# A change to a kernel

A Trainium2 kernel in raw Bass. Each change is traced through the code before it is run; then its result is given, and at the end why.

## The inputs

From the reference program:

~~~python
kernel_name = 'mk_adj_ffn_d2_adj_r2_e361f4'
~~~

The reference program's inputs, by name, type and shape:

~~~text
x: float32 [4096, 128]
adj: int32 [4096, 4096]
L0_gnn_Wq: float32 [128, 128]
L0_gnn_Wk: float32 [128, 128]
L0_ffn_ln_w: float32 [128]
L0_ffn_ln_b: float32 [128]
L0_ffn_W: float32 [128, 128]
L0_ffn_b: float32 [128]
L1_gnn_Wq: float32 [128, 128]
L1_gnn_bq: float32 [128]
L1_gnn_Wk: float32 [128, 128]
L1_gnn_bk: float32 [128]
L1_gnn_Wv: float32 [128, 128]
L1_gnn_bv: float32 [128]
L1_ffn_W1: float32 [128, 512]
L1_ffn_b1: float32 [512]
L1_ffn_Wg: float32 [512, 8]
L1_ffn_bg: float32 [8]
L1_ffn_Wd: float32 [8, 512, 128]
L1_ffn_bd: float32 [8, 128]
~~~

## The kernel

This version passes the check below. Parts that the changes do not touch are left out, as marked.

~~~python
from contextlib import ExitStack
import concourse.bass as bass
from concourse import mybir
F32 = mybir.dt.float32
F16 = mybir.dt.float16
BF16 = mybir.dt.bfloat16
I32 = mybir.dt.int32
ALU = mybir.AluOpType
ACT = mybir.ActivationFunctionType
AX = mybir.AxisListType
ds = bass.ds
P = 128
N = 4096
D = 128
T = N // P
CHUNK = 512
CHUNKS = N // CHUNK
TPC = CHUNK // P
STEPS = T // 2
ADJ = 4
STEPS_KERNEL = 30
HID = 512
HC = HID // P
E = 8
LN_EPS = 1e-5
COS_EPS = 1e-4
X_PARTS = 4
UNIT = 64.0
SHIFT = 3.5
S_MAX = 7.25
# ... lines 31 to 41 stand in the diff
BLANKS = 8
EARLY = {"ident": D, "wkq_t": 2 * D}
LATE = {"center": D, "unaug": D + 1, "unaug_t": D, "w_ffn_t": D, "wq1": D, "wk1": D, "wv1_t": D, "w1": HID, "lnw": 1,
        "lnb": 1, "bq1": 1, "b1": HC, "wg": HC * E, "bg": TPC * E, "ranks": TPC * E}
ROWS = {"last_row": D, "b_ffn": D, "bv1": D}
class Core:
    def __init__(self, nc, ctx, io):
        self.nc, self.ctx, self.io = nc, ctx, io
    def sb(self, name, shape, dt=F32, ctx=None):
        return (ctx or self.ctx).enter_context(self.nc.sbuf_tensor(name, shape, dt))
# ... lines 52 to 78 left out
def prefetch(k, sp, adj, adj_in):
    for m in range(ADJ):
        sp.dma_start(adj[m][:], k.io["adj_t"][m:m + 1]).then_inc(adj_in[m], 16)
# ... lines 82 to 92 left out
def invert_rows(k, s, pool, g):
# ... lines 94 to 99 left out
    nc.gpsimd.tensor_tensor(padded, var, k.eps[:], ALU.add).then_inc(s["inverting"], 1)
# ... lines 101 to 107 left out
def normalise_a(k, adj, adj_in):
    nc, io = k.nc, k.io
    with ExitStack() as ctx:
# ... lines 111 to 123 left out
        x_stats = row_stats(k, "ax_", ctx)
        block = ctx.enter_context(nc.Block())
        @block.sync
        def _(sp):
            x = io["x"].rearrange("(t p) d -> p t d", p=P)
            for i in range(X_PARTS):
                part = slice(T // X_PARTS * i, T // X_PARTS * (i + 1))
                sp.dma_start(k.x[:, part, :], x[:, part, :]).then_inc(x_in[i], 16)
                if i == 0:
                    sp.dma_start(k.early[:], io["early"]).then_inc(early_in, 16)
            for to, of in ((k.late[:], io["late"]), (k.rows[:], io["rows"]), (k.wd[:], io["wd"])):
                sp.dma_start(to, of).then_inc(k.late_in, 16)
            sp.dma_start(k.bd[0:1, :], io["bd"].rearrange("e d -> (e d)").unsqueeze(0)).then_inc(k.late_in, 16)
            prefetch(k, sp, adj, adj_in)
        @block.vector
        def _(dve):
# ... lines 140 to 157 left out
            def normalise(g, b):
                if past(g, 2):
                    dve.wait_ge(s["ft_ready"], g - 1)
                    dve.wait_ge(s["rows_hi"], g - 1)
                    dve.wait_ge(s["rows_lo"], g - 1)
                dve.wait_ge(x_stats["inverting"], 3 * g + 3)
                for t in range(TPC):
                    last = normalised(k, f[b][:, t, :], g, t)
                last.then_inc(s["f_ready"], 1)
# ... lines 167 to 218 left out
        def _(act):
# ... lines 220 to 234 left out
            def slot(i, b):
# ... lines 236 to 239 left out
                if has(i, 0):
                    act.wait_ge(s["ft_ready"], i + 1)
# ... lines 242 to 246 left out
        def _(pe):
            pe.wait_ge(early_in, 16)
            def keys_queries(g, b):
                pe.wait_ge(s["f_ready"], g + 1)
# ... lines 251 to 254 left out
                last.then_inc(s["ft_ready"], 1)
# ... lines 256 to 262 left out
            def turn(g):
# ... lines 264 to 266 left out
                for t in range(TPC):
                    for w in range(2):
                        last = nc.tensor.transpose(p_t[:, w, P * t:P * t + P], unit[:, 2 * t + w, :], k.ident[:])
# ... lines 270 to 276 left out
def attention(k, tag, adj, adj_in, adj_rows=None):
    nc = k.nc
    is_a = tag == "a_"
    RING = 4
# ... lines 281 to 285 left out
    with ExitStack() as ctx:
        prob = [k.sb(f"{tag}prob{i}", [P, 2 * CHUNK], F32, ctx) for i in range(RING)]
        hi = [k.sb(f"{tag}hi{i}", [P, 2 * CHUNK], F16, ctx) for i in range(RING)]
        lo = [k.sb(f"{tag}lo{i}", [P, 2 * CHUNK], F16, ctx) for i in range(RING)]
        gathered = k.sb(tag + "gathered", [P, CHUNK], F32, ctx)
        small = k.sb(tag + "small", [P, 6, TPC], F32, ctx)
        rows = k.sb(tag + "rows", [P, 4, TPC, D], F32, ctx)
        p_s = [k.ps(f"{tag}p_s{i}", [P, 2 * CHUNK], ctx) for i in range(2)]
        p_o = [k.ps(f"{tag}p_o{i}", [P, CHUNK], ctx) for i in range(2)]
        p_r = k.ps(tag + "p_r", [P, 2, 512], ctx)
        names = ("s_ready", "exp_ready", "masked", "hi_ready", "lo_ready", "lo_pool_ready", "o_ready", "gathered_ready",
                 "r_ready", "post", "row_part", "x_done", *(("split", "split_bd") if is_a else ("elu_exp",)))
# ... lines 298 to 304 stand in the diff
        def wait_split(eng, f, st):
            if st == POOL_STEP:
                eng.wait_ge(s["lo_pool_ready"], f + 1)
# ... lines 308 to 312 left out
        r_row = [p_r[:, t // 2, 129 * (t % 2):129 * (t % 2) + D] for t in range(TPC)]
        den = p_r[:, :, 0:258].rearrange("p b (t e) -> p b t e", e=129)[:, :, :, D]
        @block.sync
        def _(sp):
            def chunk(c, first):
                for q in range(CHUNKS):
                    m = CHUNKS * c + q
                    if first and q < ADJ:
                        continue
                    sp.wait_ge(s["masked"], 2 * (m - ADJ) + 2)
                    sp.dma_start(adj[q % ADJ][:], adj_dram[ds(m, 1)]).then_inc(adj_in[q % ADJ], 16)
            peeled(sp, CHUNKS, chunk)
            if not is_a:
                experts.sync(sp)
# ... lines 327 to 392 left out
        def _(act):
            def exps(f, st):
                act.wait_ge(s["s_ready"], 4 * f + st + 1)
                if exists(f - 1):
                    wait_split(act, f - 1, st)
                nc.scalar.activation(prob[st][:], p_s[st % 2][:], ACT.Exp,
                                     bias=0.0 if is_a else k.shift[:, 0:1],
                                     scale=1.0 / UNIT ** 2 if is_a else k.g_unit[:, 0:1]).then_inc(s["exp_ready"], 1)
            def highs(f, st):
                act.wait_ge(s["masked"], 4 * f + st + 1)
                wait_used(act, f, st)
                nc.scalar.copy(hi[st][:], prob[st][:]).then_inc(s["hi_ready"], 1)
            def elu(c):
                act.wait_ge(s["row_part"], c + 1)
                nc.scalar.activation(rows[:, 2], rows[:, 1], ACT.Exp).then_inc(s["elu_exp"], 1)
# ... lines 408 to 474 left out
        def _(dve):
            def mask(c, q, st):
# ... lines 477 to 480 left out
                nc.vector.scalar_tensor_tensor(prob[st][:], adj[transfer % ADJ][:, st % 2, :], 0.0, prob[st][:],
                                               ALU.is_gt, ALU.mult).then_inc(s["masked"], 1)
            def lows(f, st):
# ... lines 484 to 487 left out
                nc.vector.tensor_tensor(lo[st][:], prob[st][:], hi[st][:], ALU.subtract).then_inc(s["lo_ready"], 1)
            def leave(c, par):
# ... lines 490 to 492 left out
                nc.vector.tensor_copy(gathered[:], p_o[par][:]).then_inc(s["gathered_ready"], 1)
            def tile(c, t):
                return k.x[:, ds(TPC * c + t, 1), :]
            def finish_a(c, part):
# ... lines 497 to 502 left out
                elif part == 1:
                    dve.wait_ge(s["row_part"], 7 * c + 2)
                    nc.vector.tensor_scalar(w, empty, 0.5, 0.5, ALU.mult, ALU.add).then_inc(s["row_part"], 1)
# ... lines 506 to 509 left out
                elif part == 3:
                    dve.wait_ge(s["row_part"], 7 * c + 5)
                    nc.vector.tensor_scalar(x_factor, w_rstd, 1.0, None, ALU.add).then_inc(s["row_part"], 1)
# ... lines 513 to 531 left out
            def finish_b(c, part):
# ... lines 533 to 555 left out
                elif part == 7:
                    dve.wait_ge(s["elu_exp"], c + 1)
                    nc.vector.scalar_tensor_tensor(total, att, 0.0, expo, ALU.max, ALU.add).then_inc(s["x_done"], 1)
                elif part == 8:
                    dve.wait_ge(s["x_done"], 5 * c + 4)
                    nc.vector.scalar_tensor_tensor(x, total, -1.0, x, ALU.add, ALU.add).then_inc(s["x_done"], 1)
# ... lines 562 to 590 left out
def prepare_weights(k):
    nc = k.nc
    with ExitStack() as ctx:
# ... lines 594 to 598 left out
        own, every = (k.sb("w_" + n, [P, 4], F32, ctx) for n in ("own", "every"))
# ... lines 600 to 605 left out
        wg = k.wg[:]
# ... lines 607 to 609 left out
        def _(dve):
# ... lines 611 to 613 left out
            nc.vector.tensor_reduce(own[:, 2:3], wg, AX.X, ALU.max, apply_absolute_value=True).then_inc(s["owned"], 1)
            nc.vector.tensor_reduce(own[:, 3:4], k.w1[:], AX.X, ALU.max, apply_absolute_value=True).then_inc(s["owned"], 1)
            nc.vector.tensor_scalar(bound[:, 1, :], k.b1[:], -1.0, None, ALU.mult).then_inc(s["bounds"], 1)
            nc.vector.tensor_reduce(own[:, 1:2], wd, AX.X, ALU.max, apply_absolute_value=True).then_inc(s["owned"], 1)
# ... lines 618 to 621 left out
            nc.vector.tensor_tensor(bound[:, 0, :], bound[:, 0, :], bound[:, 1, :], ALU.add).then_inc(s["bounds"], 1)
            dve.wait_ge(s["bounds"], 3)
            nc.vector.tensor_reduce(own[:, 0:1], bound[:, 0, :], AX.X, ALU.max).then_inc(s["owned"], 1)
            dve.wait_ge(s["first"], 4)
            nc.vector.tensor_scalar(k.w_ffn[:], p_w[:], D ** 0.5, None, ALU.mult)
            nc.vector.tensor_tensor(row[:, 0, :], p_bias[0:1, :], k.b_ffn[0:1, :], ALU.add).then_inc(s["bias"], 1)
# ... lines 628 to 663 left out
        def _(act):
# ... lines 665 to 667 left out
            nc.scalar.activation(bound[:, 0, :], p_b[:, 0:HC], ACT.Sqrt, scale=float(D)).then_inc(s["rooted"], 1)
        @block.gpsimd
        def _(pool):
            pool.wait_ge(s["owned"], 4)
            nc.gpsimd.partition_all_reduce(every[:], own[:], P, bass.bass_isa.ReduceOp.max).then_inc(s["all_ready"], 1)
        @block.tensor
        def _(pe):
            pe.wait_ge(k.late_in, LOADED)
            pe.wait_ge(s["scaled"], 1)
            nc.tensor.matmul(p_w[:], k.center[:], scaled[:], start=True, stop=True).then_inc(s["first"], 1)
            nc.tensor.matmul(p_bias[0:1, :], k.lnb[:], k.w_ffn_t[:], start=True, stop=True).then_inc(s["first"], 1)
            nc.tensor.matmul(p_qk[:], k.wq1[:], k.wk1[:], start=True, stop=True).then_inc(s["first"], 1)
            nc.tensor.matmul(p_bq[0:1, :], k.bq1[:], k.wk1[:], start=True, stop=True).then_inc(s["first"], 1)
# ... lines 681 to 689 left out
def recurrence(k, x_stats):
# ... lines 691 to 694 left out
    DVE_TILES, POOL_TILES = (2, 3) * (G // 2), (1,) * G
    act_groups = [g for g in range(G) if DVE_TILES[g] + POOL_TILES[g] < TPC]
    UNIT_LAG, LEAVE_LAG = 4, 6
    with ExitStack() as ctx:
# ... lines 699 to 713 left out
        def _(sp):
            sp.dma_start(k.bd_parts[0:3, :], k.bd_three[:].rearrange("o i d -> o (i d)")).then_inc(k.blanked, 16)
            rows = k.sorted.rearrange("(n p) w -> p n w", p=P)
# ... lines 717 to 722 left out
        def _(pe):
            def start(m):
                pe.wait_ge(s["start_ready"], m + 1)
                if m >= YB:
                    pe.wait_ge(s["h_ready"], m - YB + 1)
                nc.tensor.matmul(p_y[m % YB][:], k.ident[:], z_unit[m][:], start=True, stop=True).then_inc(s["y_ready"], 1)
# ... lines 729 to 739 left out
            def linear(n, g):
                pe.wait_ge(s["zt_ready"], n + 1)
                pe.wait_ge(s["h_ready"], n + G - YB + 1)
# ... lines 743 to 759 left out
        def _(act):
# ... lines 761 to 763 left out
            def silus(n, g):
                act.wait_ge(s["h_ready"], n + 1)
# ... lines 766 to 789 left out
        def _(dve):
# ... lines 791 to 794 left out
            def add_tanh(n, g):
                dve.wait_ge(s["tanh_ready"], n + 1)
                nc.vector.scalar_tensor_tensor(h[g % R][:], tanh[g % R][:], 0.01, p_y[g % YB][:], ALU.mult, ALU.add)\
                    .then_inc(s["h_ready"], 1)
# ... lines 799 to 803 left out
            def unit(n, g):
                dve.wait_ge(s["rstd_ready"], n + 1)
                own = DVE_TILES[g]
                nc.vector.tensor_tensor(tiles(z_unit[g])[:, 0:own, :], tiles(z[g])[:, 0:own, :],
                                        stat[g][:, 1, 0:own].unsqueeze(2).broadcast_to([P, own, D]), ALU.mult).then_inc(s["unit_ready"], 1)
# ... lines 809 to 823 left out
            for g in range(G):
                dve.wait_ge(s["y_ready"], ITEMS + g + 1)
                xr = k.x[:, TPC * g:TPC * g + TPC, :]
                nc.vector.tensor_tensor(xr, xr, tiles(p_y[g % YB]), ALU.add).then_inc(s["h_ready"], 1)
                dve.wait_ge(s["h_ready"], ITEMS + g + 1)
                measure_rows(k, x_stats, g)
        @block.gpsimd
        def _(pool):
            def rstds(n, g):
                pool.wait_ge(s["measured"], n + 1)
                nc.gpsimd.tensor_tensor(stat[g][:, 0, :].rearrange("p (a b) -> p a b", b=2), parts[g][:, :, 2:6:3],
                                        k.eps_sum[:].rearrange("p (a b) -> p a b", b=2), ALU.add).then_inc(s["padded"], 1)
# ... lines 836 to 838 left out
            def unit(n, g):
                pool.wait_ge(s["rstd_ready"], n + 1)
                own = slice(DVE_TILES[g], DVE_TILES[g] + POOL_TILES[g])
# ... lines 842 to 849 left out
def normalise_b(k, x_stats, adj, adj_in):
    nc = k.nc
    with ExitStack() as ctx:
# ... lines 853 to 870 left out
        def _(dve):
            for i in range(2):
                nc.vector.memset(f[i][:, :, D - 1:D], 1.0).then_inc(s["preset"], 1)
            def slot(i, b):
                if has(i, 0):
                    if past(i, 2):
                        dve.wait_ge(s["ft_ready"], i - 1)
                        dve.wait_ge(s["rows_hi"], i - 1)
                        dve.wait_ge(s["rows_lo"], i - 1)
                    dve.wait_ge(x_stats["inverting"], 3 * i + 3)
                    for t in range(TPC):
                        last = normalised(k, f[b][:, t, 0:D - 1], i, t, D - 1)
                    last.then_inc(s["f_ready"], 1)
# ... lines 884 to 911 left out
        def _(act):
            def slot(i, b):
                if has(i, 0):
                    act.wait_ge(s["ft_ready"], i + 1)
# ... lines 916 to 929 left out
        def _(pe):
            pe.wait_ge(s["preset"], 2)
            def slot(i, b):
                if has(i, 0):
                    pe.wait_ge(s["f_ready"], i + 1)
# ... lines 935 to 938 left out
                    last.then_inc(s["ft_ready"], 1)
# ... lines 940 to 1019 left out
def row_maxima(k):
    nc = k.nc
    LIFT = 384.0
    with ExitStack() as ctx:
# ... lines 1024 to 1030 left out
        p_s = k.ps("m_p_s", [P, 2 * CHUNK], ctx)
# ... lines 1032 to 1041 left out
        def _(sp):
            with sp.If(wide(sp)):
                with sp.Fori(0, TRANSFERS) as m:
                    sp.wait_ge(s["adj_free"], 2 * m + 1)
                    sp.dma_start(adj[:], k.io["adj_t"][ds(m, 1)]).then_inc(s["adj_in"], 16)
# ... lines 1047 to 1069 left out
        def _(act):
            with act.If(wide(act)):
                act.wait_ge(s["lift_set"], 1)
                nc.scalar.activation(lifted[:, 0:1], lift[:], ACT.Identity).then_inc(s["s_free"], 1)
                with act.Fori(0, CHUNKS) as c:
                    with act.Fori(0, STEPS) as st:
# ... lines 1076 to 1078 left out
                        nc.scalar.activation(lifted[:], p_s[:], ACT.Identity, bias=lift[:, 0:1]).then_inc(s["s_free"], 1)
# ... lines 1080 to 1082 left out
        def _(dve):
            with dve.If(wide(dve)):
# ... lines 1085 to 1087 left out
                with dve.Fori(0, CHUNKS) as c:
                    nc.vector.memset(run[:], 0.0).then_inc(s["run_step"], 1)
                    with dve.Fori(0, STEPS // 2) as q:
                        for half in range(2):
# ... lines 1092 to 1095 left out
                            nc.vector.scalar_tensor_tensor(masked[:], adj[:, half, :], 0.0, lifted[:], ALU.is_gt,
# ... lines 1097 to 1106 left out
                    nc.vector.tensor_scalar(top[:, 1, :], top[:, 0, :], -LIFT, -1.0, ALU.add, ALU.mult)\
                        .then_inc(s["top_step"], 1)
                    dve.wait_ge(s["top_step"], 4 * c + 2)
                    nc.vector.scalar_tensor_tensor(top[:, 2, :], top[:, 0, :], 0.0, top[:, 1, :], ALU.is_gt,
# ... lines 1111 to 1114 left out
                    nc.vector.tensor_copy(unit[:, :, D - 1], top[:, 2, :]).then_inc(s["unit_ready"], 1)
                    dve.wait_ge(s["q_hi"], c + 1)
                    nc.vector.tensor_tensor(k.mov_lo[:, ds(CHUNK * c, CHUNK)], p_q[:], k.mov_hi[:, ds(CHUNK * c, CHUNK)],
                                            ALU.subtract)
# ... lines 1119 to 1125 stand in the diff
        room = ADJ * 4 * CHUNK // width
        self.pack = [flat[:, width * c:width * c + width].rearrange("p (t w) -> p t w", w=ROW) for c in range(room)]
        self.pack += [k.sb(f"x_pack{c}", [P, TPC, ROW], F32, ctx) for c in range(room, CHUNKS)]
        self.f_hi = [k.mov_hi[:, CHUNK * i:CHUNK * i + CHUNK] for i in range(2)]
        self.f_lo = [k.mov_lo[:, CHUNK * i:CHUNK * i + CHUNK] for i in range(2)]
        self.hid = [[prob[2 * i + h // 2][:, CHUNK * (h % 2):CHUNK * (h % 2) + CHUNK] for h in range(HC)] for i in range(2)]
        self.hid_hi, self.hid_lo = ([[m[:, CHUNK * (HC * i + h):CHUNK * (HC * i + h + 1)] for h in range(HC)] for i in range(2)]
                                    for m in (k.sta_hi, k.sta_lo))
        self.logit = k.sb("x_logit", [P, TPC, E], F32, ctx)
        self.shifted = [k.sb(f"x_shifted{i}", [P, TPC, E], F32, ctx) for i in range(2)]
        self.expo = k.sb("x_expo", [P, TPC, E], F32, ctx)
        self.chosen = k.sb("x_chosen", [P, 2, TPC, E], F32, ctx)
        self.one_hot = [k.sb(f"x_one_hot{i}", [P, TPC, E], BF16, ctx) for i in range(2)]
        self.red = k.sb("x_red", [P, 5, TPC], F32, ctx)
        self.place = k.sb("x_place", [P, 2, TPC, E], F32, ctx)
# ... lines 1141 to 1162 stand in the diff
        self.sent = [k.sem(f"x_sent{i}", ctx) for i in range(SETS)]
        self.got_in = [k.sem(f"x_got_in{i}", ctx) for i in range(self.RING)]
        self.stored = [k.sem(f"x_stored{i}", ctx) for i in range(2)]
    def stored_by(self, q):
        return 16 * sum(SPANS[q % 2:q + 1:2])
    def sync(self, sp):
        k, s, ring = self.k, self.s, self.RING
        for q in range(GROUPS):
# ... lines 1171 to 1177 stand in the diff
            for t in range(SPANS[q]):
                j = STARTS[q] + t
                row = sp.value_load(self.routed[0:1, j:j + 1], min_val=0, max_val=E * REGION)
                sp.dma_start(self.got[q % ring][:, t, :], k.sorted[ds(row, P), :]).then_inc(self.got_in[q % ring], 16)
    def got_by(self, q):
        return 16 * sum(SPANS[q % self.RING:q + 1:self.RING])
    def first_rows(self, pe, steps):
        k, s, nc = self.k, self.s, self.k.nc
        pe.wait_ge(s["f_ready"], 1)
        for t in range(TPC):
            last = nc.tensor.transpose(self.p_ft[0][:, P * t:P * t + P], self.pack[0][:, t, 0:D], k.ident[:])
        last.then_inc(s["ft_ready"], 1)
        pe.wait_ge(self.attended["exp_ready"], steps)
    def tensor(self, pe):
        k, s, nc = self.k, self.s, self.k.nc
        def turn_rows(n):
            if n < CHUNKS:
                pe.wait_ge(s["f_ready"], n + 1)
                rows, count = self.pack[n], TPC
            else:
                q = n - CHUNKS
                pe.wait_ge(self.got_in[q % self.RING], self.got_by(q))
                rows, count = self.got[q % self.RING], SPANS[q]
            if n > 1:
                pe.wait_ge(s["ft_lo"], n - 1)
            for t in range(count):
                last = nc.tensor.transpose(self.p_ft[n % 2][:, P * t:P * t + P], rows[:, t, 0:D], k.ident[:])
            last.then_inc(s["ft_ready"], 1)
        def layer(n, h):
            if h == 0:
                pe.wait_ge(s["ft_lo"], n + 1)
            wide = slice(0, P * (TPC if n < CHUNKS else SPANS[n - CHUNKS]))
            hi, lo, out = self.f_hi[n % 2][:, wide], self.f_lo[n % 2][:, wide], self.p_h[h][:, wide]
            if n > 0:
                pe.wait_ge(s["gelu_ready"], HC * (n - 1) + h + 1)
            w_hi, w_lo = (w[:, P * h:P * h + P] for w in (k.w1_hi, k.w1_lo))
            nc.tensor.matmul(out, w_hi, hi, start=True, stop=False)
            nc.tensor.matmul(out, w_hi, lo, start=False, stop=False)
            nc.tensor.matmul(out, w_lo, hi, start=False, stop=True).then_inc(s["h_ready"], 1)
# ... lines 1217 to 1232 stand in the diff
            hot = self.one_hot[c % 2]
            for t in range(TPC + 1):
                if t < TPC:
                    nc.tensor.matmul(self.p_rank[:, t, :], k.before_row[:], hot[:, t, :], start=True, stop=(t == 0))
                for u in range(t):
                    last = nc.tensor.matmul(self.p_rank[:, t, :], k.ones_bf[:], hot[:, u, :], start=(t == TPC and u == 0),
                                            stop=(u == t - 1))
            last.then_inc(s["rank_ready"], 1)
        def products(q):
            own = [ds(pe.value_load(self.order[0:1, j:j + 1], min_val=0, max_val=(E - 1) * D), D)
                   for j in range(STARTS[q], STARTS[q + 1])]
            pe.wait_ge(s["lo_ready"], HC * (q + 1))
# ... lines 1245 to 1251 stand in the diff
                out, tile = self.p_y[q % 2][:, t, :], slice(P * t, P * t + P)
                nc.tensor.matmul(out, k.ones_bf[0:3, :], k.bd_parts[0:3, own[t]], start=True, stop=False)
                for h in range(HC):
                    hi, lo = self.hid_hi[q % 2][h][:, tile], self.hid_lo[q % 2][h][:, tile]
                    w_hi, w_lo = (w[:, h, :, :].rearrange("p e d -> p (e d)")[:, own[t]] for w in (k.wd_hi, k.wd_lo))
                    nc.tensor.matmul(out, hi, w_hi, start=False, stop=False)
                    nc.tensor.matmul(out, hi, w_lo, start=False, stop=False)
                    last = nc.tensor.matmul(out, lo, w_hi, start=False, stop=(h == HC - 1))
# ... lines 1260 to 1262 left out
        pe.wait_ge(self.attended["post"], CHUNKS)
        for c in range(CHUNKS):
            if c + 2 < CHUNKS:
                turn_rows(c + 2)
            elif c == CHUNKS - 1:
                turn_rows(CHUNKS)
# ... lines 1269 to 1283 stand in the diff
                turn_rows(CHUNKS + q + 2)
            products(q)
    def scalar(self, act, elu):
        k, s, nc = self.k, self.s, self.k.nc
        def front(n):
            act.wait_ge(s["ft_ready"], n + 1)
            if n > 1:
                act.wait_ge(s["h_ready"], HC * (n - 1))
            wide = slice(0, P * (TPC if n < CHUNKS else SPANS[n - CHUNKS]))
            nc.scalar.copy(self.f_hi[n % 2][:, wide], self.p_ft[n % 2][:, wide]).then_inc(s["ft_hi"], 1)
# ... lines 1294 to 1300 stand in the diff
            nc.scalar.activation(self.hid[n % 2][h][:, wide], self.p_h[h][:, wide], ACT.Gelu, bias=k.b1[:, h:h + 1],
                                 scale=k.e_unit[:, 3:4]).then_inc(s["gelu_ready"], 1)
        def highs(q, h):
            n = CHUNKS + q
            act.wait_ge(s["gelu_ready"], HC * n + h + 1)
            if q > 1 and h == 0:
                act.wait_ge(s["y_ready"], q - 1)
            wide = slice(0, P * SPANS[q])
            nc.scalar.activation(self.hid_hi[q % 2][h][:, wide], self.hid[n % 2][h][:, wide], ACT.Copy,
                                 scale=k.e_scale[:, 0:1]).then_inc(s["hi_ready"], 1)
        def exps(c):
            act.wait_ge(s["shifts"], c + 1)
            if c > 0:
                act.wait_ge(s["weighing"], 2 * c - 1)
            nc.scalar.activation(self.expo[:], self.shifted[c % 2][:], ACT.Exp).then_inc(s["exps"], 1)
        front(0)
        for h in range(HC):
            gelu(0, h)
            if h == 1:
# ... lines 1320 to 1336 stand in the diff
                gelu(n, 0)
                gelu(n, 1)
            highs(q, 0)
            gelu(n, 2)
            highs(q, 1)
            gelu(n, 3)
            highs(q, 2)
# ... lines 1344 to 1349 stand in the diff
        tall, count, prefix, line, past_e, past_n = self.tall, self.count, self.prefix, self.line, self.past_e, self.past_n
        def wide(a):
            return a.unsqueeze(2).broadcast_to([P, TPC, E])
        def rows(c):
            dve.wait_ge(self.x_stats["inverting"], 3 * c + 3)
            for t in range(TPC):
                last = normalised(k, self.pack[c][:, t, 0:D], c, t)
            last.then_inc(s["f_ready"], 1)
        def rows_low(n):
            dve.wait_ge(s["ft_hi"], n + 1)
            if n > 1:
                dve.wait_ge(s["h_ready"], HC * (n - 1))
# ... lines 1362 to 1367 stand in the diff
                                    k.bg, ALU.add).then_inc(s["logits"], 1)
            dve.wait_ge(s["logits"], c + 1)
            nc.vector.tensor_reduce(red[:, 0, :], logit[:], AX.X, ALU.max).then_inc(s["choosing"], 1)
            dve.wait_ge(s["choosing"], 4 * c + 1)
            if c > 1:
                dve.wait_ge(s["exps"], c - 1)
            nc.vector.tensor_tensor(self.shifted[c % 2][:], logit[:], wide(red[:, 0, :]), ALU.subtract).then_inc(s["shifts"], 1)
            nc.vector.tensor_tensor(chosen[:, 0], logit[:], wide(red[:, 0, :]), ALU.is_equal).then_inc(s["choosing"], 1)
            dve.wait_ge(s["choosing"], 4 * c + 2)
            nc.vector.tensor_tensor(chosen[:, 1], chosen[:, 0], k.ranks[:], ALU.mult).then_inc(s["choosing"], 1)
            dve.wait_ge(s["choosing"], 4 * c + 3)
            nc.vector.tensor_reduce(red[:, 1, :], chosen[:, 1], AX.X, ALU.max).then_inc(s["choosing"], 1)
            dve.wait_ge(s["choosing"], 4 * c + 4)
            if c > 1:
                dve.wait_ge(s["rank_ready"], c - 1)
# ... lines 1383 to 1389 stand in the diff
                                    ALU.add).then_inc(s["placing"], 1)
            dve.wait_ge(s["placing"], self.placed(c) + 1)
            nc.vector.tensor_tensor(taken, taken, self.p_rank[:, TPC, :], ALU.add).then_inc(s["taken"], 1)
            nc.vector.tensor_tensor(place[:, 1], place[:, 0], self.one_hot[c % 2][:], ALU.mult).then_inc(s["placing"], 1)
            dve.wait_ge(s["placing"], self.placed(c) + 2)
            nc.vector.tensor_reduce(red[:, 4, :], place[:, 1], AX.X, ALU.add).then_inc(s["placing"], 1)
            dve.wait_ge(s["placing"], self.placed(c) + 3)
            nc.vector.tensor_copy(self.to_place[c][:], red[:, 4, :])
        def weigh(c):
            dve.wait_ge(s["exps"], c + 1)
            nc.vector.tensor_reduce(red[:, 2, :], expo[:], AX.X, ALU.add).then_inc(s["weighing"], 1)
            dve.wait_ge(s["weighing"], 2 * c + 1)
            nc.vector.reciprocal(red[:, 3, :], red[:, 2, :]).then_inc(s["weighing"], 1)
            dve.wait_ge(s["weighing"], 2 * c + 2)
            nc.vector.tensor_copy(self.pack[c][:, :, TAG], k.tags[:, TPC * c:TPC * c + TPC])
# ... lines 1405 to 1421 stand in the diff
            dve.wait_ge(s["placing"], done + 4)
            nc.vector.tensor_tensor(prefix[:], k.upto[:], count[:, 1, :].unsqueeze(1).broadcast_to([P, E, E]), ALU.mult)\
                .then_inc(s["placing"], 1)
            dve.wait_ge(s["placing"], done + 5)
            nc.vector.tensor_reduce(count[:, 2, :], prefix[:], AX.X, ALU.add).then_inc(s["placing"], 1)
            dve.wait_ge(s["placing"], done + 6)
            nc.vector.tensor_tensor(past_e[:], count[:, 2, :].unsqueeze(1).broadcast_to([P, TILES, E]),
                                    k.kth[:].unsqueeze(2).broadcast_to([P, TILES, E]), ALU.is_le).then_inc(s["placing"], 1)
            dve.wait_ge(s["placing"], done + 7)
            nc.vector.tensor_reduce(line[:, 1, :], past_e[:], AX.X, ALU.add).then_inc(s["placing"], 1)
            nc.vector.tensor_tensor(past_n[:], past_e[:], count[:, 1, :].unsqueeze(1).broadcast_to([P, TILES, E]), ALU.mult)\
                .then_inc(s["placing"], 1)
            dve.wait_ge(s["placing"], done + 9)
# ... lines 1435 to 1446 stand in the diff
            dve.wait_ge(s["hi_ready"], HC * q + h + 1)
            some = slice(0, P * SPANS[q])
            nc.vector.scalar_tensor_tensor(self.hid_lo[q % 2][h][:, some], self.hid[n % 2][h][:, some], k.e_scale[:, 0:1],
                                           self.hid_hi[q % 2][h][:, some], ALU.mult, ALU.subtract).then_inc(s["lo_ready"], 1)
        def send_back(q):
# ... lines 1452 to 1454 left out
            nc.vector.tensor_copy(self.to_row[par][:, 0:SPANS[q]], got[:, 0:SPANS[q], TAG])
            dve.wait_ge(s["y_ready"], q + 1)
            for t in range(SPANS[q]):
                nc.vector.scalar_tensor_tensor(self.done[par][:, t, :], self.p_y[par][:, t, :], got[:, t, GATE:GATE + 1],
                                               got[:, t, D:2 * D], ALU.mult, ALU.add).then_inc(s["done"], 1)
# ... lines 1460 to 1467 stand in the diff
        for part in range(3):
            finish(CHUNKS - 1, part)
        rows_low(1)
        rows(2)
# ... lines 1472 to 1479 stand in the diff
                finish(CHUNKS - 1, 3)
            elif c == 1:
                finish(CHUNKS - 1, 4)
# ... lines 1483 to 1497 stand in the diff
            if 0 < q < GROUPS - 1:
                rows_low(CHUNKS + q + 1)
            lows(q, HC - 1)
            if q == 0:
                places(CHUNKS - 1)
                weigh(CHUNKS - 1)
                table(SETS - 1)
            if q > 0:
                send_back(q - 1)
# ... lines 1507 to 1513 stand in the diff
            nc.gpsimd.tensor_copy(self.pack[c][:, :, D:2 * D], k.x[:, TPC * c:TPC * c + TPC, :]).then_inc(s["x_copied"], 1)
        def send(c):
            pool.wait_ge(s["x_copied"], c + 1)
            pool.wait_ge(s["f_ready"], c + 1)
# ... lines 1518 to 1524 stand in the diff
                pool.wait_ge(s["done"], STARTS[q] + t + 1)
                nc.gpsimd.indirect_dma_start(k.io["out"], bass.IndirectOffsetOnAxis(self.to_row[par][:, t:t + 1], 0),
                                             self.done[par][:, t, :], None, bounds_check=N - 1, oob_is_err=False)\
                    .then_inc(self.stored[par], 16)
        pool.wait_ge(k.blanked, 16 * (BLANKS + 1))
        pool.wait_ge(self.attended["masked"], masks // 2)
        copy_x(0)
        copy_x(1)
        invert_rows(k, self.x_stats, pool, CHUNKS - 1)
# ... lines 1534 to 1537 left out
        for q in range(GROUPS):
            store(q)
        for q in (GROUPS - 2, GROUPS - 1):
            pool.wait_ge(self.stored[q % 2], self.stored_by(q))
def build(nc, io):
    with ExitStack() as ctx:
        k = Core(nc, ctx, io)
        k.x = k.sb("x_rows", [P, T, D])
        k.row_hi, k.row_lo = (k.sb(n, [P, T, D], F16) for n in ("row_hi", "row_lo"))
        k.mov_hi, k.mov_lo = (k.sb(n, [P, N], F16) for n in ("mov_hi", "mov_lo"))
        k.sta_hi, k.sta_lo = (k.sb(n, [P, N], F16) for n in ("sta_hi", "sta_lo"))
        k.x_stats = k.sb("x_stats", [P, T // 2, 6])
        k.rstd, k.empty = (k.sb(n, [P, T]) for n in ("rstd", "empty"))
        k.early = k.sb("early", [P, sum(EARLY.values())])
        k.late = k.sb("late", [P, sum(LATE.values())])
        k.rows = k.sb("rows", [1, sum(ROWS.values())])
# ... lines 1554 to 1556 left out
        k.ident, k.wkq_t, k.center, k.unaug, k.unaug_t = (packed[n] for n in ("ident", "wkq_t", "center", "unaug", "unaug_t"))
        k.w_ffn_t, k.wq1, k.wk1, k.wv1_t, k.w1 = (packed[n] for n in ("w_ffn_t", "wq1", "wk1", "wv1_t", "w1"))
        k.lnw, k.lnb, k.bq1, k.b1, k.wg, k.bg = (packed[n] for n in ("lnw", "lnb", "bq1", "b1", "wg", "bg"))
        k.last_row, k.b_ffn, k.bv1 = (packed[n] for n in ("last_row", "b_ffn", "bv1"))
        k.ranks = packed["ranks"].rearrange("p (t e) -> p t e", e=E)
# ... lines 1562 to 1584 left out
        k.region = k.sb("region", [P, E])
        k.sorted = nc.dram_tensor("sorted_rows", (E * REGION + P, ROW), F32, kind="Internal").ap()
# ... lines 1587 to 1596 left out
        with ExitStack() as span:
            x_stats = row_stats(k, "rx_", span)
            recurrence(k, x_stats)
            adj, adj_in, adj_rows = adjacency(k, "b_", span)
# ... lines 1601 to 1606 left out
def kernel(**inputs):
# ... lines 1608 to 1626 left out
    early, late, rows = (np.concatenate([parts[n] for n in names], axis=1) for names in (EARLY, LATE, ROWS))
# ... lines 1628 to 1636 left out
    io = {n: nc.dram_tensor("in_" + n, v.shape, mybir.dt.from_np(v.dtype), kind="ExternalInput").ap()
          for n, v in arrays.items()}
    io["out"] = nc.dram_tensor("out_x", (N, D), F32, kind="ExternalOutput").ap()
# ... lines 1640 to 1642 left out
~~~

## The check

Each version is built for the chip and then run in the instruction-level simulator with its race detector on. The run must end, and the outputs must be finite and agree with the reference within bounds. A version can fail by a data race, a semaphore race, a deadlock, NaN or inf, wrong values, a read of memory that it has not written, or a refusal by the build. The simulator fills memory that was never written with NaN and refuses most reads of bytes that still belong to an earlier tile.

## Change 1, to the kernel above

~~~diff
--- before.py
+++ after.py
@@ -31,11 +31,14 @@
 REGION = N
 ROW = 2 * D + 4
 TAG, GATE = 2 * D, 2 * D + 1
-SETS = 2
-HALF = CHUNKS // SETS
-TILES = T // SETS + E - 1
-SPANS = [4, 4, 4, 4, 4, 3] + [4, 4, 4, 4, 4, 2, 1]
-FIRST_B = 6
+SET_CHUNKS = (3, 5)
+SETS = len(SET_CHUNKS)
+SET_OF = [0] * SET_CHUNKS[0] + [1] * SET_CHUNKS[1]
+SET_ROW = (0, CHUNK * SET_CHUNKS[0])
+SET_TILES = [TPC * n + E - 1 for n in SET_CHUNKS]
+MOST, TILES = TPC * max(SET_CHUNKS), max(SET_TILES)
+SPANS = [4, 4, 4, 4, 3] + [4, 4, 4, 4, 4, 4, 2, 1]
+FIRST_B = 5
 STARTS = [sum(SPANS[:q]) for q in range(len(SPANS) + 1)]
 GROUPS = len(SPANS)
 NOWHERE = 2.0 * N
@@ -298,7 +301,7 @@
         s = {n: k.sem(tag + n, ctx) for n in names}
         x_stats = row_stats(k, tag, ctx)
         if not is_a:
-            experts = Experts(k, ctx, x_stats, s, adj_rows, prob, rows, p_s, p_o, p_r)
+            experts = Experts(k, ctx, x_stats, s, adj_rows, prob, rows, gathered, p_s, p_o, p_r)
         block = ctx.enter_context(nc.Block())
         def exists(f):
             return not isinstance(f, int) or f >= 0
@@ -1119,7 +1122,7 @@
                     dve.wait_ge(s["unit_ready"], c + 1)
 class Experts:
     RING = 4
-    def __init__(self, k, ctx, x_stats, attended, adj_rows, prob, rows, p_s, p_o, p_r):
+    def __init__(self, k, ctx, x_stats, attended, adj_rows, prob, rows, gathered, p_s, p_o, p_r):
         self.k, self.x_stats, self.attended = k, x_stats, attended
         flat = adj_rows[:].rearrange("p a b c -> p (a b c)").bitcast(F32)
         width = TPC * ROW
@@ -1141,22 +1144,23 @@
         self.to_place = [k.sb(f"x_to_place{i}", [P, TPC], I32, ctx) for i in range(CHUNKS)]
         self.first = k.sb("x_first", [P, SETS, E], F32, ctx)
         self.taken = k.sb("x_taken", [P, SETS, E], F32, ctx)
-        self.tall = k.sb("x_tall", [P, E, T // SETS], F32, ctx)
+        self.tall = k.sb("x_tall", [P, E, MOST], F32, ctx)
         self.count = k.sb("x_count", [P, 3, E], F32, ctx)
         self.prefix = k.sb("x_prefix", [P, E, E], F32, ctx)
         self.past_e = k.sb("x_past_e", [P, TILES, E], F32, ctx)
         self.past_n = k.sb("x_past_n", [P, TILES, E], F32, ctx)
         self.line = k.sb("x_line", [P, 5, TILES], F32, ctx)
-        self.order, self.routed = (k.sb("x_" + n, [P, SETS * TILES], I32, ctx) for n in ("order", "routed"))
+        self.order, self.routed = (k.sb("x_" + n, [P, sum(SET_TILES)], I32, ctx) for n in ("order", "routed"))
         self.got = [k.sb(f"x_got{i}", [P, TPC, ROW], F32, ctx) for i in range(self.RING)]
         self.done = [rows[:, i] for i in range(2)]
         self.to_row = [k.sb(f"x_to_row{i}", [P, TPC], I32, ctx) for i in range(2)]
         self.p_h = [p_s[h // 2][:, CHUNK * (h % 2):CHUNK * (h % 2) + CHUNK] for h in range(HC)]
         self.p_ft = [p[:] for p in p_o]
         self.p_y = [p_r[:, i, :].rearrange("p (t d) -> p t d", t=TPC) for i in range(2)]
-        self.p_l = p_r[:, 0, 0:TPC * E].rearrange("p (t e) -> p t e", e=E)
-        self.p_rank = p_r[:, 1, 0:(TPC + 1) * E].rearrange("p (t e) -> p t e", e=E)
-        names = ("f_ready", "ft_ready", "ft_hi", "ft_lo", "h_ready", "gelu_ready", "l_ready", "logits", "shifts", "exps",
+        self.logit_t, self.p_lt = gathered, p_r[0:E, 0, :]
+        self.p_l = p_r[:, 1, 0:TPC * E].rearrange("p (t e) -> p t e", e=E)
+        self.p_rank = p_r[:, 1, TPC * E:(2 * TPC + 1) * E].rearrange("p (t e) -> p t e", e=E)
+        names = ("f_ready", "ft_ready", "ft_hi", "ft_lo", "h_ready", "gelu_ready", "lt_ready", "lt_copied", "l_ready", "logits", "shifts", "exps",
                  "choices", "choosing", "placing", "weighing", "x_copied", "rank_ready", "weighed", "taken", "table",
                  "hi_ready", "lo_ready", "y_ready", "done")
         self.s = {n: k.sem("x_" + n, ctx) for n in names}
@@ -1171,7 +1175,7 @@
             part = 0 if q < FIRST_B else 1
             if q in (0, FIRST_B):
                 sp.wait_ge(s["table"], part + 1)
-                sp.wait_ge(self.sent[part], 16 * T // SETS)
+                sp.wait_ge(self.sent[part], 16 * TPC * SET_CHUNKS[part])
             if q >= ring:
                 sp.wait_ge(s["done"], STARTS[q - ring + 1])
                 sp.wait_ge(s["ft_ready"], CHUNKS + q - ring + 1)
@@ -1217,16 +1221,21 @@
         def hidden(n):
             for h in range(HC):
                 layer(n, h)
-        def logits(c, t):
-            if t == 0:
-                pe.wait_ge(s["gelu_ready"], HC * (c + 1))
-                if c > 0:
-                    pe.wait_ge(s["logits"], c)
-            for h in range(HC):
-                last = nc.tensor.matmul(self.p_l[:, t, :], self.hid[c % 2][h][:, P * t:P * t + P], k.wg[:, E * h:E * h + E],
-                                        start=(h == 0), stop=(h == HC - 1))
-            if t == TPC - 1:
-                last.then_inc(s["l_ready"], 1)
+        def logits(c, h):
+            pe.wait_ge(s["gelu_ready"], HC * c + h + 1)
+            if h == 0 and c > 0:
+                pe.wait_ge(s["lt_copied"], c)
+            last = nc.tensor.matmul(self.p_lt, k.wg[:, E * h:E * h + E], self.hid[c % 2][h], start=(h == 0), stop=(h == HC - 1))
+            if h == HC - 1:
+                last.then_inc(s["lt_ready"], 1)
+        def turn_logits(c):
+            pe.wait_ge(s["lt_copied"], c + 1)
+            pe.wait_ge(s["taken"], c + 1)
+            if c > 0:
+                pe.wait_ge(s["logits"], c)
+            for t in range(TPC):
+                last = nc.tensor.transpose(self.p_l[:, t, :], self.logit_t[0:E, P * t:P * t + P], k.ident[0:E, 0:E])
+            last.then_inc(s["l_ready"], 1)
         def ranks(c):
             pe.wait_ge(s["choices"], c + 1)
             pe.wait_ge(s["taken"], c + 1)
@@ -1245,7 +1254,7 @@
             if q > 1:
                 pe.wait_ge(s["done"], STARTS[q - 1])
             if q == 0:
-                pe.wait_ge(s["logits"], CHUNKS)
+                pe.wait_ge(s["lt_copied"], CHUNKS)
             if q == 1:
                 pe.wait_ge(s["taken"], CHUNKS + 1)
             for t in range(SPANS[q]):
@@ -1269,15 +1278,22 @@
                 turn_rows(CHUNKS + 1)
             for i in range(TPC):
                 layer(c + 1, i)
+                if i == 1 and c > 0:
+                    turn_logits(c - 1)
                 logits(c, i)
-                if i == 1 and c > 0:
-                    ranks(c - 1)
+            if c > 0:
+                ranks(c - 1)
         for q in range(GROUPS):
-            if q + 1 < GROUPS:
+            if q == 0:
+                layer(CHUNKS + 1, 0)
+                layer(CHUNKS + 1, 1)
+                turn_logits(CHUNKS - 1)
+                layer(CHUNKS + 1, 2)
+                layer(CHUNKS + 1, 3)
+                ranks(CHUNKS - 1)
+                pe.wait_ge(s["table"], 1)
+            elif q + 1 < GROUPS:
                 hidden(CHUNKS + q + 1)
-            if q == 0:
-                pe.wait_ge(s["table"], 1)
-                ranks(CHUNKS - 1)
             if q == FIRST_B:
                 pe.wait_ge(s["table"], 2)
             if q + 2 < GROUPS:
@@ -1294,7 +1310,7 @@
         def gelu(n, h):
             act.wait_ge(s["h_ready"], HC * n + h + 1)
             if 1 < n < CHUNKS + 2:
-                act.wait_ge(s["l_ready"], n - 1)
+                act.wait_ge(s["lt_ready"], n - 1)
             elif n > 1:
                 act.wait_ge(s["lo_ready"], HC * (n - 2 - CHUNKS) + h + 1)
             wide = slice(0, P * (TPC if n < CHUNKS else SPANS[n - CHUNKS]))
@@ -1320,17 +1336,17 @@
                 front(1)
         for c in range(CHUNKS - 1):
             front(c + 2)
-            if c > 0:
-                exps(c - 1)
+            if c > 1:
+                exps(c - 2)
             for h in range(HC):
                 gelu(c + 1, h)
             if c == 1:
                 elu(CHUNKS - 1)
         front(CHUNKS + 1)
-        exps(CHUNKS - 2)
+        exps(CHUNKS - 3)
         gelu(CHUNKS, 0)
         gelu(CHUNKS, 1)
-        exps(CHUNKS - 1)
+        exps(CHUNKS - 2)
         for q in range(GROUPS):
             n = CHUNKS + q
             if q > 0:
@@ -1344,6 +1360,8 @@
             if 0 < q < GROUPS - 1:
                 front(n + 1)
             highs(q, 3)
+            if q == 0:
+                exps(CHUNKS - 1)
     def vector(self, dve, leave, finish):
         k, s, nc = self.k, self.s, self.k.nc
         logit, expo, chosen, red, place = self.logit, self.expo, self.chosen, self.red, self.place
@@ -1362,6 +1380,9 @@
             some = slice(0, P * (TPC if n < CHUNKS else SPANS[n - CHUNKS]))
             nc.vector.tensor_tensor(self.f_lo[n % 2][:, some], self.p_ft[n % 2][:, some], self.f_hi[n % 2][:, some],
                                     ALU.subtract).then_inc(s["ft_lo"], 1)
+        def copy_logits(c):
+            dve.wait_ge(s["lt_ready"], c + 1)
+            nc.vector.tensor_copy(self.logit_t[0:E, :], self.p_lt).then_inc(s["lt_copied"], 1)
         def choose(c):
             dve.wait_ge(s["l_ready"], c + 1)
             nc.vector.tensor_tensor(logit[:].rearrange("p t e -> p (t e)"), self.p_l.rearrange("p t e -> p (t e)"),
@@ -1383,7 +1404,7 @@
             nc.vector.tensor_tensor(self.one_hot[c % 2][:], chosen[:, 1], wide(red[:, 1, :]), ALU.is_equal)\
                 .then_inc(s["choices"], 1)
         def places(c):
-            taken = self.taken[:, c // HALF]
+            taken = self.taken[:, SET_OF[c]]
             dve.wait_ge(s["rank_ready"], c + 1)
             dve.wait_ge(s["taken"], c + 1)
             nc.vector.tensor_tensor(place[:, 0], self.p_rank[:, 0:TPC, :], taken.unsqueeze(1).broadcast_to([P, TPC, E]),
@@ -1405,17 +1426,19 @@
             nc.vector.tensor_scalar(self.pack[c][:, :, GATE], red[:, 3, :], k.e_back[:, 0:1], None, ALU.mult)\
                 .then_inc(s["weighed"], 1)
         def table(part):
-            own = slice(TILES * part, TILES * part + TILES)
-            done = 3 * HALF * (part + 1) + self.TABLE * part
-            dve.wait_ge(s["taken"], HALF * (part + 1) + 1)
+            first = sum(SET_TILES[:part])
+            own, some = slice(first, first + SET_TILES[part]), slice(0, SET_TILES[part])
+            chunks = sum(SET_CHUNKS[:part + 1])
+            done = 3 * chunks + self.TABLE * part
+            dve.wait_ge(s["taken"], chunks + 1)
             if part > 0:
                 dve.wait_ge(s["placing"], done)
             nc.vector.tensor_tensor(count[:, 0, :], self.taken[:, part], self.first[:, part], ALU.subtract)\
                 .then_inc(s["placing"], 1)
             nc.vector.tensor_scalar(line[:, 0, :], k.kth[:], float(P), None, ALU.mult).then_inc(s["placing"], 1)
             dve.wait_ge(s["placing"], done + 2)
-            nc.vector.tensor_tensor(tall[:], count[:, 0, :].unsqueeze(2).broadcast_to([P, E, T // SETS]),
-                                    line[:, 0, 0:T // SETS].unsqueeze(1).broadcast_to([P, E, T // SETS]), ALU.is_gt)\
+            nc.vector.tensor_tensor(tall[:], count[:, 0, :].unsqueeze(2).broadcast_to([P, E, MOST]),
+                                    line[:, 0, 0:MOST].unsqueeze(1).broadcast_to([P, E, MOST]), ALU.is_gt)\
                 .then_inc(s["placing"], 1)
             dve.wait_ge(s["placing"], done + 3)
             nc.vector.tensor_reduce(count[:, 1, :], tall[:], AX.X, ALU.add).then_inc(s["placing"], 1)
@@ -1435,12 +1458,12 @@
             nc.vector.tensor_reduce(line[:, 2, :], past_n[:], AX.X, ALU.add).then_inc(s["placing"], 1)
             nc.vector.scalar_tensor_tensor(line[:, 3, :], line[:, 1, :], float(REGION), line[:, 0, :], ALU.mult, ALU.add)\
                 .then_inc(s["placing"], 1)
-            nc.vector.tensor_scalar(self.order[:, own], line[:, 1, :], float(E - 1), float(D), ALU.min, ALU.mult)
+            nc.vector.tensor_scalar(self.order[:, own], line[:, 1, some], float(E - 1), float(D), ALU.min, ALU.mult)
             dve.wait_ge(s["placing"], done + 11)
             nc.vector.scalar_tensor_tensor(line[:, 4, :], line[:, 2, :], -float(P), line[:, 3, :], ALU.mult, ALU.add)\
                 .then_inc(s["placing"], 1)
             dve.wait_ge(s["placing"], done + 12)
-            nc.vector.tensor_scalar(self.routed[:, own], line[:, 4, :], float(REGION // SETS * part), float(E * REGION),
+            nc.vector.tensor_scalar(self.routed[:, own], line[:, 4, some], float(SET_ROW[part]), float(E * REGION),
                                     ALU.add, ALU.min).then_inc(s["table"], 1)
         def lows(q, h):
             n = CHUNKS + q
@@ -1460,8 +1483,8 @@
         rows(0)
         rows(1)
         for part in range(SETS):
-            nc.vector.tensor_scalar(self.first[:, part], k.region[:], float(REGION // SETS * part), None, ALU.add)
-            last = nc.vector.tensor_scalar(self.taken[:, part], k.region[:], float(REGION // SETS * part), None, ALU.add)
+            nc.vector.tensor_scalar(self.first[:, part], k.region[:], float(SET_ROW[part]), None, ALU.add)
+            last = nc.vector.tensor_scalar(self.taken[:, part], k.region[:], float(SET_ROW[part]), None, ALU.add)
         last.then_inc(s["taken"], 1)
         leave(CHUNKS - 1, 1)
         rows_low(0)
@@ -1472,8 +1495,18 @@
         for c in range(CHUNKS):
             nc.vector.memset(self.pack[c][:, :, GATE + 1:ROW], 0.0)
         for c in range(CHUNKS):
+            if c > 0:
+                copy_logits(c - 1)
             if c + 2 < CHUNKS:
                 rows_low(c + 2)
+            if c == CHUNKS - 1:
+                rows_low(CHUNKS)
+                rows_low(CHUNKS + 1)
+            if c > 1:
+                places(c - 2)
+                weigh(c - 2)
+            if c > 0:
+                choose(c - 1)
             if c + 3 < CHUNKS:
                 rows(c + 3)
             if c == 0:
@@ -1483,15 +1516,12 @@
             elif c == 2:
                 for part in range(7, 10):
                     finish(CHUNKS - 1, part)
-            if c == CHUNKS - 1:
-                rows_low(CHUNKS)
-                rows_low(CHUNKS + 1)
-            if c > 0:
-                places(c - 1)
-                weigh(c - 1)
-            if c % HALF == 0 and c > 0:
-                table(c // HALF - 1)
-            choose(c)
+            if c == SET_CHUNKS[0] + 1:
+                table(0)
+        copy_logits(CHUNKS - 1)
+        places(CHUNKS - 2)
+        weigh(CHUNKS - 2)
+        choose(CHUNKS - 1)
         for q in range(GROUPS):
             for h in range(HC - 1):
                 lows(q, h)
@@ -1507,7 +1537,7 @@
         send_back(GROUPS - 1)
     TABLE = 12
     def placed(self, c):
-        return 3 * c + self.TABLE * (c // HALF)
+        return 3 * c + self.TABLE * SET_OF[c]
     def gpsimd(self, pool, masks):
         k, s, nc = self.k, self.s, self.k.nc
         def copy_x(c):
@@ -1518,7 +1548,7 @@
             pool.wait_ge(s["weighed"], c + 1)
             for t in range(TPC):
                 nc.gpsimd.indirect_dma_start(k.sorted, bass.IndirectOffsetOnAxis(self.to_place[c][:, t:t + 1], 0),
-                                             self.pack[c][:, t, :], None).then_inc(self.sent[c // HALF], 16)
+                                             self.pack[c][:, t, :], None).then_inc(self.sent[SET_OF[c]], 16)
         def store(q):
             par = q % 2
             for t in range(SPANS[q]):
~~~

### Trace

1. The hunks, in order.
- Constants: sets of 3 and 5 chunks, `SET_ROW=(0,1536)`, `SET_TILES=[19,27]`, `MOST=20`, `TILES=27`, new `SPANS`, `FIRST_B=5`.
- `gathered` passed to `Experts`.
- Buffers: `tall`, `order`, `routed` resized. `logit_t` aliases `gathered`. `p_lt` is bank 0 of `p_r`, partitions 0-7. `p_l` is bank 1 columns 0-31, `p_rank` bank 1 columns 32-71. Semaphores `lt_ready`, `lt_copied` are new.
- SP: the `sent` target per set.
- PE: `logits(c,h)` rewritten, `turn_logits` added, the `products(0)` wait changed, the main loop and q loop reordered.
- ACT: `gelu` waits `lt_ready`; every `exps` call moves one slot later.
- DVE: `copy_logits` added, `places`/`table` index by set, the loop reordered.
- Pool: `sent[SET_OF[c]]`.

2. Constants. `SPANS` sums 16+3=19 for set 0 and 24+3=27 for set 1, matching `SET_TILES`. The total is 46, the width of `order`/`routed`. `SET_ROW[1]=1536` is 12*128, so tiles stay aligned. Set 0 can put at most 1536 rows in one expert's region and set 1 at most 2560, which together make `REGION`. The definition of `k.kth` is left out; `TILES` as its width would fit. SBUF growth is a few hundred bytes.

3. SP waits for `sent`: 16*4*3=192 and 16*4*5=320. Pool adds 4*16=64 per chunk, so 3 chunks give 192 and 5 give 320. These agree.

4. `placing` counts. Each `places` adds 3 and each `table` adds 12. `table(0)` runs at c=4 after `places(2)`, so done=9. `placed(3)=9+12=21` is right. `table(1)` has done=24+12=36, also right. The `taken` wait of 4 is met by 1 preset plus `places(0..2)`.

5. New operands. The `p_lt` matmul has stationary `k.wg[:, E*h:E*h+E]` [128,8] and moving `hid` [128,512], giving [8,512] fp32, exactly one bank. The transpose takes [8,128] with an 8x8 identity into [128,8]. `copy_logits` writes all 512 columns of partitions 0-7 before the transposes, which wait on `lt_copied`. All of these are legal, and their bytes are written before they are read. Could the new `logit_t` clash with the last `leave(CHUNKS-1, 1)` writing `gathered`? That call and `copy_logits` sit on DVE with `finish` parts 0-2 between them. The PE readers of `gathered` end before `post` reaches CHUNKS, if the omitted code is as its names say; the deciding lines are left out.

6. Bank 1 holds both `p_l` and `p_rank`. Can PE write one while DVE reads the other? `turn_logits(c)` waits `taken >= c+1`, which is past `places(c-1)`, and `logits >= c`, which is past the read in `choose(c-1)`. `ranks(c)` waits `choices >= c+1`, past the read in `choose(c)`. The order is turn, choose, ranks, places, turn, so nothing overlaps. The Trainium skill's PSUM page says a `first_mm` matmul clears bits only in its own bank and quadrants. The open `p_lt` group in bank 0 is therefore untouched by the transposes in bank 1. `products(0)` waits `lt_copied` 8 and `products(1)` waits `taken` 9, which closes the reuse.

7. `gelu(n)` for n from 2 to 9 waits `lt_ready >= n-1`, i.e. `logits(n-2)` has finished with `hid[n%2]`. Sound.

8. Is the new order free of cycles? First, trip c=2.
- PE: `turn_rows(4)`, layers 3, `turn_logits(1)`, `logits(2,*)`, then `ranks(1)`.
- ACT: `front(4)`, `exps(0)`, gelus of 3.
- - DVE: `copy_logits(1)`, `rows_low(4)`, `places(0)`, `weigh(0)`, `choose(1)`, `rows(5)`, then `finish` parts 7 to 9.
`weigh(0)` needs `exps(0)`, behind `front(4)`, which needs `ft_ready` 5 from `turn_rows(4)`. PE issues that at the start of its own trip 2, before `ranks(1)`. `turn_rows(4)` needs `f_ready` 5 from `rows(4)`, done in DVE trip 1. This trip runs.

9. Trips 3, 4 and 5 keep that shape: PE issues `turn_rows(c+2)` at the head of trip c, and c=5 issues `turn_rows(7)`. At c=4 `table(0)` follows `choose(3)` with its counts met. After trip 5 of PE, `ft_ready` has counted n=0..7, value 8.

10. Trip c=6. On PE, `c + 2 < CHUNKS` is 8<8, false, and `elif c == CHUNKS - 1` is false. No `turn_rows` runs. `turn_rows(CHUNKS)` comes only at the head of trip 7. PE trip 6 is `layer(7,i)`, `turn_logits(5)`, `logits(6,i)`, and then, new in this change, `if c > 0: ranks(c - 1)`, which is `ranks(5)`. It opens with `pe.wait_ge(s["choices"], c + 1)`, i.e. `choices >= 6`.

11. Who gives the sixth `choices`? `choose(5)`. DVE runs `choose(c - 1)` in trip 6, after `places(4)` and `weigh(4)`. `weigh(4)` begins with `dve.wait_ge(s["exps"], c + 1)`, i.e. `exps >= 5`, so it needs `exps(4)`.

12. Who runs `exps(4)`? ACT's trip 6 is `front(c + 2)` = `front(8)`, then `exps(c - 2)` = `exps(4)`. The earlier trips 2-5 ran `exps(0..3)`, so `exps` is 4. `front(8)` begins with `act.wait_ge(s["ft_ready"], n + 1)`, i.e. `ft_ready >= 9`. The ninth increment comes from `turn_rows(8)`, in PE trip 7.

13. The cycle closes. PE `ranks(5)` waits for DVE `choose(5)`. DVE `weigh(4)`, in front of it, waits for ACT `exps(4)`. ACT `front(8)`, in front of that, waits for PE `turn_rows(8)`, which is behind `ranks(5)`. Could a hidden line supply an extra `ft_ready`? The printed waits `ft_ready >= n+1` count exactly one per n, so an extra would break them. DVE reaches `weigh(4)`: `places(4)` needs `rank_ready` 5, from `ranks(4)` at the end of PE trip 5. Nothing earlier on DVE supplies `choices` 6.

14. Did the old order avoid it? `choose(5)` ran in DVE trip 5, before the trip-6 `weigh(5)` that needed ACT past `front(8)`. PE's `ranks(5)` was thus satisfied and PE reached `turn_rows(8)`. Moving `choose(c-1)` behind `weigh(c-2)` removed that slack just where PE skips its `turn_rows`.

15. The tail is briefly checked. `exps(7)` after `highs(0,3)` precedes `weigh(7)` after `lows(0,3)`, which is consistent, though never reached.

16. Weighing: banks, counts and operands hold on the printed lines. The three-engine wait cycle in trip 6 depends on no timing or data, since each queue issues in program order. The forecast is a deadlock at `ranks(5)` / `weigh(4)` / `front(8)`.

Verdict before the run: it deadlocks (chance of passing: 3 in 100).

### Result

The version deadlocked.

~~~text
DeadlockException: Deadlock detected!
simulate(): machine quiescent with 11 timeline(s) still parked — deadlock:
  Core 0: DVE waits for ACT, ACT waits for PE, PE waits for DVE.
  The program has branches, so an instruction said to be still to come may never run.
  Core 0: DVE is stuck at I-13758 (TensorReduce, kernel.py:1421): x_exps (Sem233) is 4 and must be >= 5. ACT I-12028 (Activation, kernel.py:1331) would add 1, but comes 4 instructions after I-12024, where ACT is stuck; 3 more instructions would add to it.
  Core 0: ACT is stuck at I-12024 (EventSemaphore, just before kernel.py:1309): x_ft_ready (Sem223) is 8 and must be >= 9. PE I-8752 (Matmult, kernel.py:1208) would add 1, but comes 19 instructions after I-8732, where PE is stuck; 12 more instructions would add to it.
  Core 0: PE is stuck at I-8732 (EventSemaphore, just before kernel.py:1245): x_choices (Sem234) is 5 and must be >= 6. DVE I-13778 (TensorTensor, kernel.py:1404) would add 1, but comes 12 instructions after I-13758, where DVE is stuck; 2 more instructions wo
~~~

## Trying a fix

Steps 10 to 13 found this fault. DVE in `weigh(4)` has `x_exps` 4 of 5, ACT in `front(8)` has `x_ft_ready` 8 of 9, PE in `ranks(5)` has `x_choices` 5 of 6. A repair can free `exps(4)` from `turn_rows(8)`; issuing it before `front(8)` does so.

~~~diff
--- before.py
+++ after.py
@@ -1336,7 +1336,7 @@
                 front(1)
         for c in range(CHUNKS - 1):
-            front(c + 2)
             if c > 1:
                 exps(c - 2)
+            front(c + 2)
             for h in range(HC):
                 gelu(c + 1, h)
~~~

`exps(c - 2)` needs `choose(c - 2)` and `weigh(c - 3)`, both in DVE trip c-1, which ask ACT only for work of its own trip c-1. So `exps(4)` frees `weigh(4)`, `choose(5)`, `ranks(5)` and then `turn_rows(8)`. In the tail PE heads trip 7 with both `turn_rows`, so `front(9)` before `exps(5)` is harmless. No count or space changes. The risk is a fault in the never-reached group loop or in omitted lines such as Pool's sends. Chance of passing: 85 in 100.

The patched version passed the check.

The pass confirms that trip 6 and the group loop now finish in the simulator; the patched version was not run on a chip. The swap cures the cycle and keeps the change. It gives up letting `front(c + 2)` go ahead of `exps(c - 2)` in trips 2 to 5, which did not need it. The forecast's "ask ACT only for work of its own trip c-1" is too narrow: `choose(c - 2)` also rests, through PE, on the gelus of trip c-2. Nothing later than trip c-1 is asked.

## Why change 1 failed

Each engine passes its waits in program order, so a wait also holds back everything behind it in its queue. The code and the message give this rule. Before the change, `exps(4)` stood in ACT trip 5 behind `front(7)`, whose rows PE turns in trip 5. On a chip the same waits would hang: the Trainium skill's page on debugging hangs lists unsatisfiable semaphore waits as a usual cause.

The trace in hindsight. Steps 10 to 13 decided it: they found the trip in which PE has no `turn_rows` and followed the waits around three engines.

Two statements are false, and neither alters the verdict. The last sentence of step 14 blames the move of `choose(c-1)` behind `weigh(c-2)`, but `choose(5)` followed `weigh(4)` in the old order too. The slack went when `exps(4)` moved one ACT trip later, behind `front(8)`. Step 1 calls `order` and `routed` resized, but their width was 2*23=46 before and is 19+27=46 after.

Step 5 rested partly on left-out lines for the readers of `gathered`, and step 2 left the definition of `k.kth` open. The pass of the patched version shows that the checker raised no objection to either. It also bears out step 15, whose tail the failing run did not reach.

To carry over. When stages of a software pipeline are shifted by one trip on several in-order engines, walk the trips in which one engine's prefetch is skipped, comes later or stops, as near the end here. Check there that no consumer waits for that prefetch ahead of work which the prefetching engine itself still needs.
